# A change to a kernel

A Trainium2 kernel in raw Bass. Each change is traced through the code before it is run; then its result is given, and at the end why.

## The inputs

The reference program's inputs, by name, type and shape:

~~~text
x: float32 [2708, 256]
adj: float32 [2708, 2708]
L0_gnn_gat_W: float32 [3, 256, 256]
L0_gnn_gat_a: float32 [3, 512, 1]
L0_gnn_edge_Wih: float32 [768, 256]
L0_gnn_edge_Whh: float32 [768, 256]
L0_gnn_edge_bih: float32 [768]
L0_gnn_edge_bhh: float32 [768]
L0_gnn_node_Wih: float32 [768, 256]
L0_gnn_node_Whh: float32 [768, 256]
L0_gnn_node_bih: float32 [768]
L0_gnn_node_bhh: float32 [768]
L0_ffn_Wr: float32 [256, 8]
L0_ffn_br: float32 [8]
L0_ffn_W1: float32 [8, 256, 512]
L0_ffn_b1: float32 [8, 512]
L0_ffn_W2: float32 [8, 512, 256]
L0_ffn_b2: float32 [8, 256]
L0_ffn_gamma: float32 [256]
L0_ffn_beta: float32 [256]
~~~

## The kernel

This version passes the check below. Parts that the changes do not touch are left out, as marked.

~~~python
from contextlib import ExitStack
import concourse.bass as bass
from concourse import mybir
P = 128
N = 2708
D = 256
KD = D // P
NT = (N + P - 1) // P
NP = NT * P
HEADS = 3
NC2 = 2 * HEADS
ALPHA = 0.2
NEG_INF = -9000000000000000.0
LN_EPS = 1e-5
E = 8
F = 512
FT = F // P
TOP_K = 2
CAPACITY = float(-(-N * 5 // (4 * E)))
GB = 4
NG = (NT + GB - 1) // GB
GSIZE = [min(GB, NT - GB * g) for g in range(NG)]
CH = GB * P
NCH = NG
LAST = NCH - 1
# ... lines 26 to 35 left out
        self.eng, self.sem, self.n = eng, sem, 0
# ... lines 37 to 40 left out
def build(nc, x_in, adj_t, adj_n, diag_in, ident_in, notid_in, gat_wt_in, gat_w_in, gat_a_in,
          gru_w_in, gru_b_in, wr_in, br_in, w1_in, b1_in, w2_in, b2_in, gamma_in, beta_in, out):
    s_dram = nc.dram_tensor("supportT_scratch", (P, KD, NP), F32, kind="Internal").ap()
    es_dram = nc.dram_tensor("attentionT_scratch", (P, KD, NP), F32, kind="Internal").ap()
    h_dram = nc.dram_tensor("normedT_scratch", (P, KD, NP), F32, kind="Internal").ap()
    eminus_dram = nc.dram_tensor("eminus_scratch", (HEADS, NP), F32, kind="Internal").ap()
    with ExitStack() as keep:
        def sb(name, shape, dt, ctx=keep):
# ... lines 49 to 61 stand in the diff
            with ExitStack() as sums:
                shared["up"] = sb("up", [P, NT, 20], BF16, sums)
# ... lines 64 to 75 stand in the diff
    chain(dve.tensor_scalar(mean, mean, 0.5, None, ALU.mult))
    chain(dve.tensor_tensor(tmp, st[:, :, 1], st[:, :, 4], ALU.subtract))
    chain(dve.scalar_tensor_tensor(tmp, tmp, 0.25, tmp, ALU.mult, ALU.mult))
    chain(dve.tensor_tensor(var, st[:, :, 2], st[:, :, 5], ALU.add))
    chain(dve.scalar_tensor_tensor(var, var, 1.0 / D, tmp, ALU.mult, ALU.add))
def norm_stage(nc, sh, x_in, ident_in, notid_in, gat_wt_in, gat_a_in, h_dram):
    ident, h_mov, up, um = sh["ident"], sh["h_mov"], sh["up"], sh["um"]
    XC = [0, 6, 12, 18, NT]
    with ExitStack() as ctx:
        def sb(name, shape, dt):
            return ctx.enter_context(nc.sbuf_tensor(name, shape, dt))
        def sem(name):
            return ctx.enter_context(nc.semaphore(name))
# ... lines 89 to 100 left out
        psT = ctx.enter_context(nc.psum_tensor("n_psT", [P, 2, 512], F32))
        psV = ctx.enter_context(nc.psum_tensor("n_psV", [P, KD, 2, HEADS], F32))
        psU = ctx.enter_context(nc.psum_tensor("n_psU", [P, 512], F32))
        x_here = [sem(f"n_x_here{c}") for c in range(len(XC) - 1)]
        consts_here = sem("n_consts_here")
# ... lines 106 to 113 left out
        lo_done = sem("n_lo_done")
# ... lines 115 to 202 left out
        def _(pe):
# ... lines 204 to 229 left out
            pair(0, True)
            with pe.Fori(1, NT // 2) as i:
# ... lines 232 to 238 stand in the diff
        def sb(name, shape, dt):
            return ctx.enter_context(nc.sbuf_tensor(name, shape, dt))
        def sem(name):
            return ctx.enter_context(nc.semaphore(name))
# ... lines 243 to 255 left out
        psT = ctx.enter_context(nc.psum_tensor("s_psT", [P, 512], F32))
        psB = ctx.enter_context(nc.psum_tensor("s_psB", [P, 2, 512], F32))
        a_here = sem("s_a_here")
        diag_off = sem("s_diag_off")
        hi_done = sem("s_hi_done")
        lo_done = sem("s_lo_done")
        masks_done = sem("s_masks_done")
# ... lines 263 to 274 left out
        block = ctx.enter_context(nc.Block())
        @block.sync
        def _(sp):
# ... lines 278 to 283 stand in the diff
                pool.wait_ge(sT_done, t + 1)
                pool.dma_start(s_dram[:, :, bass.ds(t * P, P)], sT[:]).then_inc(sT_out, 16)
                pool.wait_ge(sT_out, 16 * (t + 1))
            with pool.Fori(0, NT) as t:
                store(t)
        @block.scalar
        def _(act):
            def split(t, u):
                act.wait_ge(diag_off, t + 1)
                if not isinstance(t, int) or t >= 2:
                    act.wait_ge(mains_done, t - 1)
                act.copy(hi[:, u], a_ring[:, u]).then_inc(hi_done, 1)
            def load(t, u):
                act.wait_ge(a_here, 16 * t)
                act.wait_ge(lo_done, t - 1)
                act.wait_ge(masks_done, t - 1)
                act.dma_start(a_ring[:, u], adj_t[t]).then_inc(a_here, 16)
# ... lines 301 to 377 left out
        def _(pe):
# ... lines 379 to 412 left out
            main(NT - 1, 1, lambda: post(NT - 2))
            post(NT - 1)
# ... lines 415 to 421 stand in the diff
    TR = 3
    SPI = 2 * HEADS
    LE = 3
    EE = 2
# ... lines 426 to 430 left out
    with ExitStack() as ctx:
        def sb(name, shape, dt):
            return ctx.enter_context(nc.sbuf_tensor(name, shape, dt))
        def sem(name):
            return ctx.enter_context(nc.semaphore(name))
        w_nat = sb("a_w", [P, SPI, NP], F32)
# ... lines 437 to 454 left out
        psW = ctx.enter_context(nc.psum_tensor("a_psW", [P, TR, 512], F32))
        psO = ctx.enter_context(nc.psum_tensor("a_psO", [P, 2, 512], F32))
# ... lines 457 to 463 stand in the diff
        diag_off = sem("a_diag_off")
        mask_done = sem("a_mask_done")
        logits_done = sem("a_logits_done")
        nmx_done = sem("a_nmx_done")
        exp_done = sem("a_exp_done")
        w_pool = sem("a_w_pool")
        w_dve = sem("a_w_dve")
        tr_done = sem("a_tr_done")
        hi_done = sem("a_hi_done")
        lo_done = sem("a_lo_done")
# ... lines 474 to 494 left out
        def loop(eng, body):
            body(0, False)
            with eng.Fori(1, ITERS - 1) as i:
                body(i, False)
# ... lines 499 to 507 stand in the diff
                if k % HEADS == HEADS - 1:
                    return
                pool.wait_ge(exp_done, SPI * i + k + 1)
                w = w_nat[:, k]
                pool.tensor_tensor(w, w, a_ring[:, k // HEADS], ALU.mult).then_inc(w_pool, 1)
            def store(t):
                pool.wait_ge(esT_done, t + 1)
                pool.dma_start(es_dram[:, :, bass.ds(t * P, P)], esT[:]).then_inc(esT_out, 16)
            def body(i, last):
                for k in range(SPI):
                    if not (last and k + EE >= SPI):
# ... lines 519 to 526 stand in the diff
        @block.scalar
        def _(act):
            act.dma_start(gw_raw, gat_w_in).then_inc(gw_here, 16)
            has_negatives = act.value_load(sh["negtot"][0:1, 0:1])
            act.wait_ge(gw_here, 16)
            act.copy(gw[:, :, :, 0:D], gw_raw).then_inc(gw_hi, 1)
            act.wait_ge(gw_lo, 1)
            def rare(i, k):
                s = SPI * i + k
                with act.If(has_negatives > 0):
                    at_least(act, rare_here, 16 * s)
                    at_least(act, tr_done, NG * (s - SPI + 2))
                    act.dma_start(w_nat[:, (k + 1) % SPI],
                                  eminus_dram[k % HEADS:k % HEADS + 1, :].to_broadcast([P, NP])).then_inc(rare_here, 16)
# ... lines 541 to 575 left out
            def load(t, u):
                act.wait_ge(a_here, 16 * t)
                act.wait_ge(w_pool, 2 * (t - 1))
                act.wait_ge(w_dve, t - 1)
                act.dma_start(a_ring[:, u], adj_n[t]).then_inc(a_here, 16)
# ... lines 581 to 619 left out
        def _(dve):
# ... lines 621 to 662 left out
            def weights(i, k, half):
                if half == 0:
                    dve.wait_ge(exp_done, SPI * i + k + 1)
                c = slice(half * HALF, (half + 1) * HALF)
                w = w_nat[:, k, c]
                ins = dve.tensor_tensor(w, w, a_ring[:, k // HEADS, c], ALU.mult)
                if half:
                    ins.then_inc(w_dve, 1)
# ... lines 671 to 731 left out
            masks(0, 0)
            for k in range(LE):
# ... lines 734 to 739 stand in the diff
            gather(STEPS - 1, SPI - 1)
            gT_half(STEPS - 1)
            es_sum(NT - 1)
        @block.tensor
        def _(pe):
            def transposes(i, k, gi):
                if gi == 0:
                    t = 2 * i + k // HEADS
                    if k % HEADS == HEADS - 1:
                        pe.wait_ge(w_dve, t + 1)
                    else:
                        pe.wait_ge(w_pool, 2 * t + k % HEADS + 1)
# ... lines 752 to 791 left out
            def body(i, last):
                for k in range(SPI):
                    s = SPI * i + k
                    before = k > 0 or not isinstance(i, int) or i > 0
# ... lines 796 to 809 left out
                transposes(0, 0, gi)
            loop(pe, body)
# ... lines 812 to 818 stand in the diff
        def sb(name, shape, dt):
            return ctx.enter_context(nc.sbuf_tensor(name, shape, dt))
        def sem(name):
# ... lines 822 to 828 stand in the diff
        brz = sb("r_brz", [P, 2, 2 * KD], F32)
        raw = sb("r_raw", [P, 2, 3, KD, CH], F32)
        v_hi = sb("r_hi", [P, 2, 3, KD, CH], F32R)
# ... lines 832 to 841 stand in the diff
        psZ = ctx.enter_context(nc.psum_tensor("r_psZ", [P, 2, 512], F32))
        psH = ctx.enter_context(nc.psum_tensor("r_psH", [P, 512], F32))
        psN = ctx.enter_context(nc.psum_tensor("r_psN", [P, 512], F32))
# ... lines 845 to 855 stand in the diff
        z_ready = sem("r_z_ready")
# ... lines 857 to 869 left out
        def positive(eng, s, v):
            if not isinstance(v, int) or v > 0:
                eng.wait_ge(s, v)
        def chunks(eng, body):
            body(0, WIDTHS[0])
            with eng.Fori(1, LAST) as c:
                body(c, CH)
# ... lines 877 to 901 stand in the diff
                k = UNITS * c + u
                act.wait_ge(r_ready, k + 1)
                positive(act, mix_done, k - 1)
                act.activation(r[:, u % 2, 0:w], psR[:, u % 2, 0:w], ACT.Sigmoid,
                               bias=brz[:, g, f:f + 1]).then_inc(r_done, 1)
                act.wait_ge(z_ready, k + 1)
                act.activation(z[:, u % 2, 0:w], psZ[:, u % 2, 0:w], ACT.Sigmoid,
                               bias=brz[:, g, KD + f:KD + f + 1]).then_inc(z_done, 1)
                act.wait_ge(t2_done, k + 1)
                positive(act, mix_done, k)
# ... lines 912 to 928 stand in the diff
                    load_after(c)
            def split_next(c):
                if isinstance(c, int):
# ... lines 932 to 950 left out
        def _(dve):
            dve.wait_ge(consts_here, 32)
# ... lines 953 to 964 stand in the diff
            def unit(c, u, w):
                g, f = u // KD, u % KD
                k = UNITS * c + u
                dve.wait_ge(r_done, k + 1)
                dve.wait_ge(h_ready, k + 1)
                dve.scalar_tensor_tensor(t1[:, 0:w], psH[:, 0:w], b[:, 2 * g + 1, 2 * KD + f:2 * KD + f + 1],
                                         r[:, u % 2, 0:w], ALU.add, ALU.mult).then_inc(t_step, 1)
                dve.wait_ge(t_step, k + 1)
                dve.wait_ge(n_ready, k + 1)
                positive(dve, n_done, k)
# ... lines 975 to 981 stand in the diff
                dve.wait_ge(mix_step, 3 * k + 2)
                if g == 0:
                    dve.tensor_tensor(total[:, f, 0:w], n[:, 0:w], t4[:, 0:w], ALU.add).then_inc(mix_step, 1)
                    dve.wait_ge(mix_step, 3 * k + 3)
                    dve.nop().then_inc(mix_done, 1)
                else:
                    dve.tensor_tensor(t3[:, 0:w], n[:, 0:w], t4[:, 0:w], ALU.add).then_inc(mix_step, 1)
                    dve.wait_ge(mix_step, 3 * k + 3)
                    dve.tensor_tensor(total[:, f, 0:w], total[:, f, 0:w], t3[:, 0:w], ALU.add).then_inc(mix_done, 1)
            def finish(c, tiles):
                for q in range(tiles):
                    t = GB * c + q
                    dve.wait_ge(tr_done, t + 1)
                    dve.scalar_tensor_tensor(x1[:, t], psX[:, q % 2, 0:D], diag[:, bass.ds(t, 1)], x[:, t],
# ... lines 996 to 1011 stand in the diff
            body(LAST, WIDTHS[LAST], 0)
# ... lines 1013 to 1019 stand in the diff
                for j, (g, m, k, a, v) in enumerate(terms):
                    last = pe.matmul(ps[:, 0:w], a[:, g, k, col:col + P], v[:, c % 2, m, k, 0:w],
                                     start=(j == 0), stop=(j == len(terms) - 1))
                return last
# ... lines 1024 to 1030 stand in the diff
                gate(psZ[:, u % 2], D + f * P, (ih, hh), c, w).then_inc(z_ready, 1)
                positive(pe, t_step, k)
                gate(psH, 2 * D + f * P, (hh,), c, w).then_inc(h_ready, 1)
                positive(pe, t2_done, k)
                gate(psN, 2 * D + f * P, (ih,), c, w).then_inc(n_ready, 1)
            def natural(c, tiles):
                pe.wait_ge(mix_done, UNITS * (c + 1))
                for q in range(tiles):
                    t = GB * c + q
                    if q >= 2:
                        pe.wait_ge(x1_done, t - 1)
                    for f in range(KD):
# ... lines 1043 to 1061 stand in the diff
        def sem(name):
            return ctx.enter_context(nc.semaphore(name))
# ... lines 1064 to 1067 left out
        xn = sb("f_xn", [P, NT, D], F32)
# ... lines 1069 to 1072 left out
        wr = sb("f_wr", [P, KD, E], F32)
        br = sb("f_br", [1, E], F32)
        row = sb("f_row", [1, 16, E], F32)
# ... lines 1076 to 1085 stand in the diff
        b2s = sb("f_b2s", [P, D], F32)
        gamma = sb("f_gamma", [P, D], F32)
        beta = sb("f_beta", [P, D], F32)
        hid = sb("f_hid", [P, 2, CH], F32)
# ... lines 1090 to 1095 stand in the diff
        var3 = sb("f_var3", [P, GB], F32)
        tmp3 = sb("f_tmp3", [P, GB], F32)
        std3 = sb("f_std3", [P, GB], F32)
        rstd3 = sb("f_rstd3", [P, GB], F32)
        psT = ctx.enter_context(nc.psum_tensor("f_psT", [P, 3, 512], F32))
        psO = ctx.enter_context(nc.psum_tensor("f_psO", [P, GB, 512], F32))
        psM = ctx.enter_context(nc.psum_tensor("f_psM", [P, 512], F32))
        consts_here = sem("f_consts_here")
# ... lines 1104 to 1115 left out
        wb_ready = sem("f_wb_ready")
        wb_done = sem("f_wb_done")
# ... lines 1118 to 1124 stand in the diff
        w2_hi_done = sem("f_w2_hi_done")
        w2_lo_done = sem("f_w2_lo_done")
        xb_done = sem("f_xb_done")
        x1b_done = sem("f_x1b_done")
        hid_ready = sem("f_hid_ready")
        gelu_done = sem("f_gelu_done")
# ... lines 1131 to 1137 stand in the diff
        s3_done = sem("f_s3_done")
        o_done = sem("f_o_done")
# ... lines 1140 to 1143 left out
        def positive(eng, s, v):
            if not isinstance(v, int) or v > 0:
                eng.wait_ge(s, v)
        @block.sync
        def _(sp):
# ... lines 1149 to 1160 stand in the diff
            pool.wait_ge(consts_here, 64)
            pool.wait_ge(xn_done, NT)
            pool.tensor_tensor(x1[:], x1[:], beta[:].rearrange("p (o d) -> p o d", o=1).to_broadcast([P, NT, D]),
                               ALU.add).then_inc(x1b_done, 1)
            pool.wait_ge(x1b_done, 1)
            def finish(c, tiles):
                pool.wait_ge(o_done, GB * c + tiles)
                g = gamma[:].rearrange("p (o d) -> p o d", o=1).to_broadcast([P, tiles, D])
                pool.tensor_tensor(o[:, 0:tiles], o[:, 0:tiles], g, ALU.mult).then_inc(og_done, 1)
                pool.wait_ge(og_done, c + 1)
                pool.tensor_tensor(o[:, 0:tiles], o[:, 0:tiles], x1[:, bass.ds(GB * c, tiles)],
                                   ALU.add).then_inc(oo_done, 1)
                pool.wait_ge(oo_done, c + 1)
                pool.dma_start(out[bass.ds(GB * c, tiles)].rearrange("t p d -> p t d"),
                               o[:, 0:tiles]).then_inc(stored, 16)
# ... lines 1176 to 1180 left out
        def _(act):
            act.wait_ge(var_done, 1)
            act.activation(tmp[:], var[:], ACT.Sqrt, bias=eps[:, 0:1]).then_inc(std_done, 1)
# ... lines 1184 to 1190 left out
            act.copy(wb[:], psM[:, 32:32 + TOP_K]).then_inc(wb_done, 1)
            for g in range(NG):
                for k in range(KD):
                    j = KD * g + k
                    n = GSIZE[g] * P
# ... lines 1196 to 1221 stand in the diff
            moments(dve, chain, stats, mean[:], var[:], tmp[:])
            dve.nop().then_inc(var_done, 1)
            dve.wait_ge(std_done, 1)
            chain(dve.reciprocal(rstd[:], tmp[:]))
            with dve.Fori(0, NT) as t:
                dve.tensor_scalar(xn[:, t], x1[:, t], mean[:, bass.ds(t, 1)], rstd[:, bass.ds(t, 1)],
                                  ALU.subtract, ALU.mult).then_inc(xn_done, 1)
            dve.wait_ge(consts_here, 64)
# ... lines 1230 to 1233 left out
            dve.tensor_scalar(col[:, 0:1], col[:, 0:1], -1.0, None, ALU.mult).then_inc(ex_need, 1)
# ... lines 1235 to 1247 left out
            dve.max_index(idx[:], row[:, 8], row[:, 7]).then_inc(idx_done, 1)
            dve.tensor_scalar(col[:, 4:5], row[:, 8, 0:1], -1.0, None, ALU.mult).then_inc(ex_need, 1)
            dve.wait_ge(ex_done, 3)
            chain(dve.reciprocal(col[:, 8:9], col[:, 5:6]))
            dve.tensor_scalar(row[:, 10, 0:TOP_K], row[:, 9, 0:TOP_K], col[:, 8:9], None, ALU.mult).then_inc(top_done, 1)
            for g in range(NG):
                for k in range(KD):
                    j = KD * g + k
                    n = GSIZE[g] * P
                    dve.wait_ge(x_hi_done, j + 1)
                    dve.tensor_tensor(xT_lo[:, k, g * CH:g * CH + n], psT[:, j % 3, 0:n],
# ... lines 1259 to 1317 stand in the diff
            for k in range(KD):
                for t in range(NT):
# ... lines 1320 to 1325 left out
            pe.wait_ge(consts_here, 64)
# ... lines 1327 to 1339 left out
            pe.wait_ge(top_done, 1)
            pe.matmul(psM[:, 32:32 + TOP_K], ones[0:1, :], row[:, 10, 0:TOP_K], start=True, stop=True).then_inc(wb_ready, 1)
# ... lines 1342 to 1353 stand in the diff
                for n, (k, a, v) in enumerate(terms):
                    last = pe.matmul(ps, a[:, x, k, cols], v[:, k, bass.ds(c * CH, w)],
                                     start=(n == 0), stop=(n == len(terms) - 1))
                last.then_inc(hid_ready, 1)
# ... lines 1358 to 1381 stand in the diff
    import numpy as np
    import concourse.bacc as bacc
# ... lines 1384 to 1430 left out
~~~

## The check

Each version is built for the chip and then run in the instruction-level simulator with its race detector on. The run must end, and the outputs must be finite and agree with the reference within bounds. A version can fail by a data race, a semaphore race, a deadlock, NaN or inf, wrong values, a read of memory that it has not written, or a refusal by the build. The simulator fills memory that was never written with NaN and refuses most reads of bytes that still belong to an earlier tile.

## Change 1, to the kernel above

~~~diff
--- before.py
+++ after.py
@@ -49,13 +49,16 @@
             return ctx.enter_context(nc.sbuf_tensor(name, shape, dt))
         ident = sb("ident", [P, P], F32)
         eps = sb("eps", [P, 1], F32)
+        a_ring = sb("a_ring", [P, 2, NP], F32)
+        adj_here = keep.enter_context(nc.semaphore("adj_here"))
+        gru_w_here = [keep.enter_context(nc.semaphore(f"gru_w_here{g}")) for g in range(4)]
         with ExitStack() as graph:
             shared = dict(
                 ident=ident, eps=eps,
                 notid=sb("notid", [P, P], F32, graph),
                 h_mov=sb("h_mov", [P, NT, 2 * D], F32R, graph),
                 logit=sb("logit", [P, HEADS, NP], F32, graph),
-                a_ring=sb("a_ring", [P, 2, NP], F32, graph),
+                a_ring=a_ring,
                 neg=sb("neg", [P, NT], F32, graph),
                 negtot=sb("negtot", [P, 1], U32, graph),
             )
@@ -64,12 +67,12 @@
                 shared["ones"] = sb("ones", [P, P], F32, sums)
                 shared["um"] = sb("um", [P, NT, 20], BF16, sums)
                 norm_stage(nc, shared, x_in, ident_in, notid_in, gat_wt_in, gat_a_in, h_dram)
-                support_stage(nc, shared, adj_t, s_dram, eminus_dram)
-            attention_stage(nc, shared, adj_n, gat_w_in, es_dram, eminus_dram)
+                support_stage(nc, shared, adj_t, s_dram, eminus_dram, adj_n, adj_here)
+            attention_stage(nc, shared, adj_n, adj_here, gat_w_in, es_dram, eminus_dram, gru_w_in, gru_w_here)
         x1 = sb("x1", [P, NT, D], F32)
         stats = sb("stats", [P, NT, 6], F32)
-        gru_stage(nc, ident, x1, stats, x_in, diag_in, gru_w_in, gru_b_in, s_dram, es_dram, h_dram)
-        ffn_stage(nc, ident, eps, x1, stats, wr_in, br_in, w1_in, b1_in, w2_in, b2_in,
+        gru_stage(nc, ident, a_ring, x1, stats, x_in, diag_in, gru_w_in, gru_w_here, gru_b_in, s_dram, es_dram, h_dram)
+        ffn_stage(nc, ident, eps, a_ring, x1, stats, wr_in, br_in, w1_in, b1_in, w2_in, b2_in,
                   gamma_in, beta_in, out)
 def moments(dve, chain, st, mean, var, tmp):
     chain(dve.tensor_tensor(mean, st[:, :, 1], st[:, :, 4], ALU.add))
@@ -232,7 +235,7 @@
                 pair(i, False)
 def eps_of(sh):
     return sh["eps"][:, 0:1]
-def support_stage(nc, sh, adj_t, s_dram, eminus_dram):
+def support_stage(nc, sh, adj_t, s_dram, eminus_dram, adj_n, adj_here):
     ident, ones, notid, h_mov, logit = sh["ident"], sh["ones"], sh["notid"], sh["h_mov"], sh["logit"]
     a_ring, up, um, neg = sh["a_ring"], sh["up"], sh["um"], sh["neg"]
     with ExitStack() as ctx:
@@ -278,6 +281,12 @@
             sp.dma_start(a_ring[:, 0], adj_t[0]).then_inc(a_here, 16)
             sp.wait_ge(a_here, 16)
             sp.dma_start(a_ring[:, 1], adj_t[1]).then_inc(a_here, 16)
+            for u in range(2):
+                sp.wait_ge(masks_done, NT - 1 + u)
+                sp.wait_ge(lo_done, NT - 1 + u)
+                if u:
+                    sp.wait_ge(adj_here, 16)
+                sp.dma_start(a_ring[:, u], adj_n[u]).then_inc(adj_here, 16)
         @block.gpsimd
         def _(pool):
             def store(t):
@@ -415,7 +424,7 @@
             pe.wait_ge(neg_here, 1)
             pe.wait_ge(bcast_done, NT)
             pe.matmul(psT[:, 256:257], ones[:], negsum[:], start=True, stop=True).then_inc(neg_all, 1)
-def attention_stage(nc, sh, adj_n, gat_w_in, es_dram, eminus_dram):
+def attention_stage(nc, sh, adj_n, a_here, gat_w_in, es_dram, eminus_dram, gru_w_in, gru_w_here):
     ident, notid, h_mov, logit, a_ring = sh["ident"], sh["notid"], sh["h_mov"], sh["logit"], sh["a_ring"]
     LT = 3
     WR = 4
@@ -457,7 +466,6 @@
         psG = ctx.enter_context(nc.psum_tensor("a_psG", [P, 512], F32))
         psE = ctx.enter_context(nc.psum_tensor("a_psE", [P, D], F32))
         psX = ctx.enter_context(nc.psum_tensor("a_psX", [P, 512], F32))
-        a_here = sem("a_a_here")
         gw_here = sem("a_gw_here")
         gw_hi = sem("a_gw_hi")
         gw_lo = sem("a_gw_lo")
@@ -499,9 +507,10 @@
             body(ITERS - 1, True)
         @block.sync
         def _(sp):
-            sp.dma_start(a_ring[:, 0], adj_n[0]).then_inc(a_here, 16)
-            sp.wait_ge(a_here, 16)
-            sp.dma_start(a_ring[:, 1], adj_n[1]).then_inc(a_here, 16)
+            sp.wait_ge(w_pool, 2 * NT)
+            sp.wait_ge(w_dve, NT)
+            for g in range(2):
+                sp.dma_start(landing(a_ring, g, 0, KD, 3 * D), gru_w_in[g]).then_inc(gru_w_here[g], 16)
         @block.gpsimd
         def _(pool):
             def weights(i, k):
@@ -519,8 +528,8 @@
                         weights(*later(i, k, EE))
                     if k % HEADS == HEADS - 1 and (k > HEADS or not isinstance(i, int) or i):
                         store(2 * i + k // HEADS - 1)
-            for k in range(EE):
-                weights(0, k)
+            pool.wait_ge(w_pool, 1)
+            weights(0, 1)
             loop(pool, body)
             store(NT - 1)
             pool.wait_ge(esT_out, 16 * NT)
@@ -734,6 +743,9 @@
                 logits(0, k, 0)
                 logits(0, k, 1)
                 maximum(0, k)
+                if k == 1:
+                    dve.wait_ge(exp_done, 1)
+                    dve.tensor_tensor(w_nat[:, 0], w_nat[:, 0], a_ring[:, 0], ALU.mult).then_inc(w_pool, 1)
             diagonal(0, 1)
             masks(0, 1)
             loop(dve, body)
@@ -812,7 +824,9 @@
             g_transposes(STEPS - 1)
             project(STEPS - 1, SPI - 1)
             es_transposes(NT - 1)
-def gru_stage(nc, ident, x1, stats, x_in, diag_in, gru_w_in, gru_b_in, s_dram, es_dram, h_dram):
+def landing(a_ring, u, start, k, m):
+    return a_ring[:, u, start:start + k * m].rearrange("p (k m) -> p k m", k=k)
+def gru_stage(nc, ident, a_ring, x1, stats, x_in, diag_in, gru_w_in, w_here, gru_b_in, s_dram, es_dram, h_dram):
     WIDTHS = [CH] * (NCH - 1) + [GSIZE[LAST] * P]
     UNITS = 4
     with ExitStack() as ctx:
@@ -822,7 +836,7 @@
             return ctx.enter_context(nc.semaphore(name))
         x = sb("r_x", [P, NT, D], F32)
         diag = sb("r_diag", [P, NT], F32)
-        w_raw = sb("r_w_raw", [P, 2, KD, 3 * D], F32)
+        w_raw = [landing(a_ring, g, 0, KD, 3 * D) for g in range(2)]
         w_hi = sb("r_w_hi", [P, 4, KD, 3 * D], F32R)
         w_lo = sb("r_w_lo", [P, 4, KD, 3 * D], F32R)
         b = sb("r_b", [P, 4, 3 * KD], F32)
@@ -832,10 +846,11 @@
         v_lo = sb("r_lo", [P, 2, 3, KD, CH], F32R)
         r = sb("r_r", [P, 2, CH], F32)
         z = sb("r_z", [P, 2, CH], F32)
-        t1 = sb("r_t1", [P, CH], F32)
-        t2 = sb("r_t2", [P, CH], F32)
-        n = sb("r_n", [P, CH], F32)
-        t3 = sb("r_t3", [P, CH], F32)
+        WSIZE = KD * 3 * D
+        t1 = a_ring[:, 0, WSIZE:WSIZE + CH]
+        t2 = a_ring[:, 0, WSIZE + CH:WSIZE + 2 * CH]
+        n = a_ring[:, 1, WSIZE:WSIZE + CH]
+        t3 = a_ring[:, 1, WSIZE + CH:WSIZE + 2 * CH]
         t4 = sb("r_t4", [P, CH], F32)
         total = sb("r_total", [P, KD, CH], F32)
         psR = ctx.enter_context(nc.psum_tensor("r_psR", [P, 2, 512], F32))
@@ -845,11 +860,11 @@
         psX = ctx.enter_context(nc.psum_tensor("r_psX", [P, 2, 512], F32))
         consts_here = sem("r_consts_here")
         x_here = sem("r_x_here")
-        w_here = [sem(f"r_w_here{g}") for g in range(4)]
         w_hi_done = sem("r_w_hi_done")
         w_lo_done = sem("r_w_lo_done")
         brz_done = sem("r_brz_done")
         raw_here = sem("r_raw_here")
+        att_here = sem("r_att_here")
         v_hi_done = sem("r_v_hi_done")
         v_lo_done = sem("r_v_lo_done")
         r_ready = sem("r_r_ready")
@@ -877,25 +892,28 @@
             body(LAST, WIDTHS[LAST])
         @block.sync
         def _(sp):
-            for g in range(4):
-                if g >= 2:
-                    sp.wait_ge(w_lo_done, g - 1)
-                sp.dma_start(w_raw[:, g % 2], gru_w_in[g]).then_inc(w_here[g], 16)
-                if g == 1:
-                    sp.dma_start(b[:], gru_b_in).then_inc(consts_here, 16)
-                    sp.dma_start(diag[:], diag_in).then_inc(consts_here, 16)
-                    sp.dma_start(x[:], x_in.rearrange("t p d -> p t d")).then_inc(x_here, 16)
+            sp.dma_start(b[:], gru_b_in).then_inc(consts_here, 16)
+            sp.dma_start(diag[:], diag_in).then_inc(consts_here, 16)
+            for g in range(2, 4):
+                sp.wait_ge(w_lo_done, g - 1)
+                sp.dma_start(w_raw[g % 2], gru_w_in[g]).then_inc(w_here[g], 16)
+            sp.wait_ge(w_here[3], 16)
+            sp.dma_start(x[:], x_in.rearrange("t p d -> p t d")).then_inc(x_here, 16)
         @block.scalar
         def _(act):
             def load(c, w):
-                positive(act, raw_here, 48 * c)
+                positive(act, raw_here, 32 * c)
+                positive(act, att_here, 16 * c)
                 positive(act, mix_done, UNITS * (c - 1))
-                for m, src in enumerate((s_dram, es_dram, h_dram)):
-                    act.dma_start(raw[:, c % 2, m, :, 0:w], src[:, :, bass.ds(c * CH, w)]).then_inc(raw_here, 16)
-            def split(c, w):
-                act.wait_ge(raw_here, 48 * (c + 1))
+                for m, (src, here) in enumerate(((s_dram, raw_here), (h_dram, raw_here), (es_dram, att_here))):
+                    act.dma_start(raw[:, c % 2, m, :, 0:w], src[:, :, bass.ds(c * CH, w)]).then_inc(here, 16)
+            def split(c, w, sources=range(3)):
                 positive(act, n_ready, UNITS * (c - 1))
-                for m in range(3):
+                for m in sources:
+                    if m == 0:
+                        act.wait_ge(raw_here, 32 * (c + 1))
+                    if m == 2:
+                        act.wait_ge(att_here, 16 * (c + 1))
                     act.copy(v_hi[:, c % 2, m, :, 0:w], raw[:, c % 2, m, :, 0:w]).then_inc(v_hi_done, 1)
             def unit(c, u, w):
                 g, f = u // KD, u % KD
@@ -912,17 +930,23 @@
                 act.activation(n[:, 0:w], t2[:, 0:w], ACT.Tanh,
                                bias=b[:, 2 * g, 2 * KD + f:2 * KD + f + 1]).then_inc(n_done, 1)
             load(0, WIDTHS[0])
-            for g in range(4):
+            def split_weights(g):
                 act.wait_ge(w_here[g], 16)
-                act.copy(w_hi[:, g], w_raw[:, g % 2]).then_inc(w_hi_done, 1)
-            load(1, WIDTHS[1])
+                act.copy(w_hi[:, g], w_raw[g % 2]).then_inc(w_hi_done, 1)
+            split_weights(0)
+            split_weights(1)
+            split(0, WIDTHS[0], (0, 1))
             act.wait_ge(brz_done, 1)
-            split(0, WIDTHS[0])
             def body(c, w):
                 first = isinstance(c, int) and c == 0
                 last = isinstance(c, int) and c == LAST
                 for u in range(UNITS):
                     unit(c, u, w)
+                    if u == 0 and first:
+                        split_weights(2)
+                        split_weights(3)
+                        split(0, WIDTHS[0], (2,))
+                        load(1, WIDTHS[1])
                     if u == 1 and not last:
                         split_next(c)
                 if not last:
@@ -953,12 +977,12 @@
             for g in range(2):
                 last = dve.tensor_tensor(brz[:, g], b[:, 2 * g, 0:2 * KD], b[:, 2 * g + 1, 0:2 * KD], ALU.add)
             last.then_inc(brz_done, 1)
-            for g in range(4):
+            def split_weights(g):
                 dve.wait_ge(w_hi_done, g + 1)
-                dve.tensor_tensor(w_lo[:, g], w_raw[:, g % 2], w_hi[:, g].bitcast(F32),
+                dve.tensor_tensor(w_lo[:, g], w_raw[g % 2], w_hi[:, g].bitcast(F32),
                                   ALU.subtract).then_inc(w_lo_done, 1)
-            def split(c, w):
-                for m in range(3):
+            def split(c, w, sources=range(3)):
+                for m in sources:
                     dve.wait_ge(v_hi_done, 3 * c + m + 1)
                     dve.tensor_tensor(v_lo[:, c % 2, m, :, 0:w], raw[:, c % 2, m, :, 0:w],
                                       v_hi[:, c % 2, m, :, 0:w].bitcast(F32), ALU.subtract).then_inc(v_lo_done, 1)
@@ -975,7 +999,7 @@
                 dve.tensor_tensor(t2[:, 0:w], psN[:, 0:w], t1[:, 0:w], ALU.add).then_inc(t2_done, 1)
                 dve.wait_ge(n_done, k + 1)
                 dve.wait_ge(z_done, k + 1)
-                hraw = raw[:, c % 2, 2, f, 0:w]
+                hraw = raw[:, c % 2, 1, f, 0:w]
                 dve.tensor_tensor(t3[:, 0:w], hraw, n[:, 0:w], ALU.subtract).then_inc(mix_step, 1)
                 dve.wait_ge(mix_step, 3 * k + 1)
                 dve.tensor_tensor(t4[:, 0:w], t3[:, 0:w], z[:, u % 2, 0:w], ALU.mult).then_inc(mix_step, 1)
@@ -996,16 +1020,23 @@
                                              ALU.mult, ALU.add).then_inc(x1_done, 1)
                     dve.wait_ge(x1_done, t + 1)
                     dve.bn_stats(stats[:, t], x1[:, t]).then_inc(st_done, 1)
-            split(0, WIDTHS[0])
-            dve.wait_ge(x_here, 16)
+            split_weights(0)
+            split_weights(1)
+            split(0, WIDTHS[0], (0, 1))
             def body(c, w, nxt):
-                if not (isinstance(c, int) and c == 0):
+                first = isinstance(c, int) and c == 0
+                if not first:
                     finish(c - 1, GB)
                 for u in range(UNITS):
                     unit(c, u, w)
+                    if u == 0 and first:
+                        split_weights(2)
+                        split_weights(3)
+                        split(0, WIDTHS[0], (2,))
                     if u == 1 and nxt:
                         split(c + 1, nxt)
             body(0, WIDTHS[0], WIDTHS[1])
+            dve.wait_ge(x_here, 16)
             with dve.Fori(1, LAST - 1) as c:
                 body(c, CH, CH)
             body(LAST - 1, WIDTHS[LAST - 1], WIDTHS[LAST])
@@ -1013,7 +1044,6 @@
             finish(LAST, GSIZE[LAST])
         @block.tensor
         def _(pe):
-            pe.wait_ge(w_lo_done, 4)
             def gate(ps, col, sources, c, w):
                 terms = [(g, m, k, a, v) for g, m in sources for k in range(KD)
                          for a, v in ((w_hi, v_hi), (w_hi, v_lo), (w_lo, v_hi))]
@@ -1024,7 +1054,7 @@
             def unit(c, u, w):
                 g, f = u // KD, u % KD
                 k = UNITS * c + u
-                ih, hh = (2 * g, g), (2 * g + 1, 2)
+                ih, hh = (2 * g, 2 * g), (2 * g + 1, 1)
                 positive(pe, r_done, k - 1)
                 gate(psR[:, u % 2], f * P, (ih, hh), c, w).then_inc(r_ready, 1)
                 positive(pe, z_done, k - 1)
@@ -1043,19 +1073,29 @@
                         last = pe.transpose(psX[:, q % 2, f * P:(f + 1) * P], total[:, f, q * P:(q + 1) * P], ident[:])
                     last.then_inc(tr_done, 1)
             def body(c, w):
+                first = isinstance(c, int) and c == 0
+                if first:
+                    pe.wait_ge(w_lo_done, 2)
+                pe.wait_ge(v_lo_done, 3 * c + 2)
+                unit(c, 0, w)
+                if not first:
+                    natural(c - 1, GB)
+                unit(c, 1, w)
+                if first:
+                    pe.wait_ge(w_lo_done, 4)
                 pe.wait_ge(v_lo_done, 3 * (c + 1))
-                unit(c, 0, w)
-                if not (isinstance(c, int) and c == 0):
-                    natural(c - 1, GB)
-                for u in range(1, UNITS):
+                for u in range(KD, UNITS):
                     unit(c, u, w)
             chunks(pe, body)
             natural(LAST, GSIZE[LAST])
-def ffn_stage(nc, ident, eps, x1, stats, wr_in, br_in, w1_in, b1_in, w2_in, b2_in,
+def ffn_stage(nc, ident, eps, a_ring, x1, stats, wr_in, br_in, w1_in, b1_in, w2_in, b2_in,
               gamma_in, beta_in, out):
     WIDTHS = [CH] * (NCH - 1) + [GSIZE[LAST] * P]
     ROWS_LAST = N - (NT - 1) * P
     EF = TOP_K * FT
+    BANK = [e % 3 for e in range(EF)]
+    AFTER = {1: (3,), 2: (4,), 3: (5,), 4: (6,), 5: (7,)}
+    AFTER_NEXT = {6: (0,), 7: (1, 2)}
     with ExitStack() as ctx:
         def sb(name, shape, dt):
             return ctx.enter_context(nc.sbuf_tensor(name, shape, dt))
@@ -1076,10 +1116,10 @@
         col = sb("f_col", [1, 16], F32)
         idx = sb("f_idx", [1, E], U32)
         wb = sb("f_wb", [P, TOP_K], F32)
-        w1r = sb("f_w1r", [P, TOP_K, KD, F], F32)
+        w1r = [landing(a_ring, k, 0, KD, F) for k in range(TOP_K)]
         w1_hi = sb("f_w1_hi", [P, TOP_K, KD, F], F32R)
         w1_lo = sb("f_w1_lo", [P, TOP_K, KD, F], F32R)
-        w2r = sb("f_w2r", [P, TOP_K, FT, D], F32)
+        w2r = [landing(a_ring, k, KD * F, FT, D) for k in range(TOP_K)]
         w2 = sb("f_w2", [P, EF, 2 * D], F32R)
         b1 = sb("f_b1", [P, TOP_K, FT], F32)
         b2 = sb("f_b2", [P, TOP_K, D], F32)
@@ -1090,6 +1130,7 @@
         hid_hi = sb("f_hid_hi", [P, EF, CH], F32R)
         hid_lo = sb("f_hid_lo", [P, EF, CH], F32R)
         y = sb("f_y", [P, GB, D], F32)
+        y_low = sb("f_y_low", [P, GB, D], F32)
         o = sb("f_o", [P, GB, D], F32)
         st = sb("f_st", [P, GB, 6], F32)
         mean3 = sb("f_mean3", [P, GB], F32)
@@ -1118,7 +1159,9 @@
         xt_done = sem("f_xt_done")
         x_hi_done = sem("f_x_hi_done")
         x_lo_done = sem("f_x_lo_done")
-        w_here = [sem(f"f_w_here{k}") for k in range(TOP_K)]
+        w1_here = [sem(f"f_w1_here{k}") for k in range(TOP_K)]
+        w2_here = [sem(f"f_w2_here{k}") for k in range(TOP_K)]
+        b_here = sem("f_b_here")
         w1_hi_done = sem("f_w1_hi_done")
         w1_lo_done = sem("f_w1_lo_done")
         w2_scaled = sem("f_w2_scaled")
@@ -1131,7 +1174,8 @@
         h_hi_done = sem("f_h_hi_done")
         h_lo_done = sem("f_h_lo_done")
         out_ready = sem("f_out_ready")
-        y_step = sem("f_y_step")
+        y_high_done = sem("f_y_high_done")
+        y_low_done = sem("f_y_low_done")
         y_done = sem("f_y_done")
         v3_step = sem("f_v3_step")
         v3_done = sem("f_v3_done")
@@ -1149,12 +1193,13 @@
             for dst, src in ((wr, wr_in), (br, br_in), (gamma, gamma_in), (beta, beta_in)):
                 sp.dma_start(dst[:], src).then_inc(consts_here, 16)
             sp.wait_ge(idx_done, 1)
-            for k in range(TOP_K):
-                e = sp.value_load(idx[0:1, k:k + 1], min_val=0, max_val=E - 1)
-                sp.dma_start(w1r[:, k], w1_in[e]).then_inc(w_here[k], 16)
-                sp.dma_start(w2r[:, k], w2_in[e]).then_inc(w_here[k], 16)
-                sp.dma_start(b1[:, k], b1_in[e]).then_inc(w_here[k], 16)
-                sp.dma_start(b2[:, k], b2_in[e]).then_inc(w_here[k], 16)
+            chosen = [sp.value_load(idx[0:1, k:k + 1], min_val=0, max_val=E - 1) for k in range(TOP_K)]
+            for k, e in enumerate(chosen):
+                sp.dma_start(b1[:, k], b1_in[e]).then_inc(b_here, 16)
+                sp.dma_start(w1r[k], w1_in[e]).then_inc(w1_here[k], 16)
+                sp.dma_start(w2r[k], w2_in[e]).then_inc(w2_here[k], 16)
+            for k, e in enumerate(chosen):
+                sp.dma_start(b2[:, k], b2_in[e]).then_inc(b_here, 16)
         @block.gpsimd
         def _(pool):
             pool.memset(ones[:], 1.0).then_inc(ones_set, 1)
@@ -1196,26 +1241,38 @@
                     act.wait_ge(xt_done, j + 1)
                     act.copy(xT_hi[:, k, g * CH:g * CH + n], psT[:, j % 3, 0:n]).then_inc(x_hi_done, 1)
             for k in range(TOP_K):
-                act.wait_ge(w_here[k], 64)
-                act.copy(w1_hi[:, k], w1r[:, k]).then_inc(w1_hi_done, 1)
+                act.wait_ge(w1_here[k], 16)
+                act.copy(w1_hi[:, k], w1r[k]).then_inc(w1_hi_done, 1)
                 act.wait_ge(w2_scaled, k + 1)
-                act.copy(w2[:, k * FT:(k + 1) * FT, 0:D], w2r[:, k]).then_inc(w2_hi_done, 1)
+                act.copy(w2[:, k * FT:(k + 1) * FT, 0:D], w2r[k]).then_inc(w2_hi_done, 1)
+            act.wait_ge(b_here, 32 * TOP_K)
+            def low_half(c, w):
+                act.wait_ge(out_ready, EF * (c + 1))
+                positive(act, y_high_done, c)
+                act.copy(y_low[:, 0:w // P], psO[:, 0:w // P, D:2 * D]).then_inc(y_low_done, 1)
+            def deviation(c, w):
+                act.wait_ge(v3_done, c + 1)
+                act.activation(std3[:, 0:w // P], var3[:, 0:w // P], ACT.Sqrt, bias=eps[:, 0:1]).then_inc(s3_done, 1)
             def chunk(c, w):
                 for e in range(EF):
                     j = EF * c + e
                     act.wait_ge(hid_ready, j + 1)
                     positive(act, h_lo_done, j - 1)
-                    act.activation(hid[:, e % 2, 0:w], psT[:, e % 2, 0:w], ACT.Gelu,
+                    act.activation(hid[:, e % 2, 0:w], psT[:, BANK[e], 0:w], ACT.Gelu,
                                    bias=b1[:, e // FT, e % FT:e % FT + 1]).then_inc(gelu_done, 1)
                     act.wait_ge(gelu_done, j + 1)
                     positive(act, out_ready, EF * (c - 1) + e + 1)
                     act.copy(hid_hi[:, e, 0:w], hid[:, e % 2, 0:w]).then_inc(h_hi_done, 1)
-                act.wait_ge(v3_done, c + 1)
-                act.activation(std3[:, 0:w // P], var3[:, 0:w // P], ACT.Sqrt, bias=eps[:, 0:1]).then_inc(s3_done, 1)
+                    if e == 0 and not (isinstance(c, int) and c == 0):
+                        low_half(c - 1, CH)
+                    if e == 4 and not (isinstance(c, int) and c == 0):
+                        deviation(c - 1, CH)
             chunk(0, WIDTHS[0])
             with act.Fori(1, LAST) as c:
                 chunk(c, CH)
             chunk(LAST, WIDTHS[LAST])
+            low_half(LAST, WIDTHS[LAST])
+            deviation(LAST, WIDTHS[LAST])
         @block.vector
         def _(dve):
             chain = Chain(dve, dve_step)
@@ -1259,59 +1316,80 @@
                                       xT_hi[:, k, g * CH:g * CH + n].bitcast(F32), ALU.subtract).then_inc(x_lo_done, 1)
             dve.wait_ge(wb_done, 1)
             for k in range(TOP_K):
-                dve.wait_ge(w_here[k], 64)
-                dve.tensor_scalar(w2r[:, k], w2r[:, k], wb[:, k:k + 1], None, ALU.mult).then_inc(w2_scaled, 1)
                 dve.wait_ge(w1_hi_done, k + 1)
-                dve.tensor_tensor(w1_lo[:, k], w1r[:, k], w1_hi[:, k].bitcast(F32), ALU.subtract).then_inc(w1_lo_done, 1)
+                dve.tensor_tensor(w1_lo[:, k], w1r[k], w1_hi[:, k].bitcast(F32), ALU.subtract).then_inc(w1_lo_done, 1)
+                dve.wait_ge(w2_here[k], 16)
+                dve.tensor_scalar(w2r[k], w2r[k], wb[:, k:k + 1], None, ALU.mult).then_inc(w2_scaled, 1)
                 dve.wait_ge(w2_hi_done, k + 1)
-                dve.tensor_tensor(w2[:, k * FT:(k + 1) * FT, D:2 * D], w2r[:, k],
+                dve.tensor_tensor(w2[:, k * FT:(k + 1) * FT, D:2 * D], w2r[k],
                                   w2[:, k * FT:(k + 1) * FT, 0:D].bitcast(F32), ALU.subtract).then_inc(w2_lo_done, 1)
+            dve.wait_ge(b_here, 32 * TOP_K)
             chain(dve.tensor_scalar(b2s[:], b2[:, 0], wb[:, 0:1], None, ALU.mult))
             chain(dve.scalar_tensor_tensor(b2s[:], b2[:, 1], wb[:, 1:2], b2s[:], ALU.mult, ALU.add))
-            def chunk(c, w):
-                tiles = w // P
-                for e in range(EF):
-                    j = EF * c + e
-                    dve.wait_ge(h_hi_done, j + 1)
-                    dve.tensor_tensor(hid_lo[:, e, 0:w], hid[:, e % 2, 0:w], hid_hi[:, e, 0:w].bitcast(F32),
-                                      ALU.subtract).then_inc(h_lo_done, 1)
-                    if e < tiles:
-                        t = GB * c + e
-                        dve.tensor_tensor(xn[:, t], xn[:, t], b2s[:], ALU.add).then_inc(xb_done, 1)
-                dve.wait_ge(out_ready, EF * (c + 1))
+            def low_part(c, e, w):
+                j = EF * c + e
+                dve.wait_ge(h_hi_done, j + 1)
+                dve.tensor_tensor(hid_lo[:, e, 0:w], hid[:, e % 2, 0:w], hid_hi[:, e, 0:w].bitcast(F32),
+                                  ALU.subtract).then_inc(h_lo_done, 1)
+            def bias(c, e, tiles):
+                if e < tiles:
+                    t = GB * c + e
+                    dve.tensor_tensor(xn[:, t], xn[:, t], b2s[:], ALU.add).then_inc(xb_done, 1)
+            def high_half(c, tiles):
+                dve.wait_ge(y_low_done, c + 1)
+                dve.tensor_tensor(y[:, 0:tiles], psO[:, 0:tiles, 0:D], y_low[:, 0:tiles],
+                                  ALU.add).then_inc(y_high_done, 1)
+            def add_bias(c, tiles):
+                dve.wait_ge(y_high_done, c + 1)
                 dve.wait_ge(xb_done, GB * c + tiles)
+                dve.tensor_tensor(y[:, 0:tiles], y[:, 0:tiles], xn[:, bass.ds(GB * c, tiles)],
+                                  ALU.add).then_inc(y_done, 1)
+            def statistics(c, tiles):
+                dve.wait_ge(y_done, c + 1)
                 for q in range(tiles):
-                    t = GB * c + q
-                    dve.tensor_tensor(y[:, q], psO[:, q, 0:D], xn[:, t], ALU.add).then_inc(y_step, 1)
-                    dve.wait_ge(y_step, t + 1)
-                    dve.tensor_tensor(y[:, q], psO[:, q, D:2 * D], y[:, q], ALU.add).then_inc(y_done, 1)
-                for q in range(tiles):
-                    dve.wait_ge(y_done, GB * c + q + 1)
                     last = dve.bn_stats(st[:, q], y[:, q])
                 last.then_inc(v3_step, 1)
-                dve.wait_ge(v3_step, 6 * c + 1)
+                dve.wait_ge(v3_step, 4 * c + 1)
                 s_, m_, v_, p_ = st[:, 0:tiles], mean3[:, 0:tiles], var3[:, 0:tiles], tmp3[:, 0:tiles]
                 dve.tensor_tensor(m_, s_[:, :, 1], s_[:, :, 4], ALU.add)
                 dve.tensor_tensor(p_, s_[:, :, 1], s_[:, :, 4], ALU.subtract)
                 dve.tensor_tensor(v_, s_[:, :, 2], s_[:, :, 5], ALU.add).then_inc(v3_step, 1)
-                dve.wait_ge(v3_step, 6 * c + 2)
+                dve.wait_ge(v3_step, 4 * c + 2)
                 dve.tensor_scalar(m_, m_, 0.5, None, ALU.mult)
                 dve.scalar_tensor_tensor(p_, p_, 0.25, p_, ALU.mult, ALU.mult).then_inc(v3_step, 1)
-                dve.wait_ge(v3_step, 6 * c + 3)
+                dve.wait_ge(v3_step, 4 * c + 3)
                 dve.scalar_tensor_tensor(v_, v_, 1.0 / D, p_, ALU.mult, ALU.add).then_inc(v3_done, 1)
+            def normalise(c, tiles):
                 dve.wait_ge(s3_done, c + 1)
                 dve.reciprocal(rstd3[:, 0:tiles], std3[:, 0:tiles]).then_inc(v3_step, 1)
-                dve.wait_ge(v3_step, 6 * c + 4)
+                dve.wait_ge(v3_step, 4 * c + 4)
                 positive(dve, stored, 16 * c)
                 for q in range(tiles):
                     dve.tensor_scalar(o[:, q], y[:, q], mean3[:, q:q + 1], rstd3[:, q:q + 1],
                                       ALU.subtract, ALU.mult).then_inc(o_done, 1)
-                dve.wait_ge(o_done, GB * c + tiles)
-                dve.nop().then_inc(v3_step, 2)
+            def chunk(c, w):
+                first = isinstance(c, int) and c == 0
+                for e in range(EF):
+                    low_part(c, e, w)
+                    if not first:
+                        if e == 0:
+                            high_half(c - 1, GB)
+                        if e == 1:
+                            add_bias(c - 1, GB)
+                        if e == 2:
+                            statistics(c - 1, GB)
+                        if e == 5:
+                            normalise(c - 1, GB)
+                    bias(c, e, w // P)
             chunk(0, WIDTHS[0])
             with dve.Fori(1, LAST) as c:
                 chunk(c, CH)
             chunk(LAST, WIDTHS[LAST])
+            tiles = GSIZE[LAST]
+            high_half(LAST, tiles)
+            add_bias(LAST, tiles)
+            statistics(LAST, tiles)
+            normalise(LAST, tiles)
         @block.tensor
         def _(pe):
             pe.wait_ge(ones_set, 1)
@@ -1342,12 +1420,13 @@
             for j in range(3, KD * NG):
                 x_transposes(j)
             pe.wait_ge(x_lo_done, KD * NG)
-            pe.wait_ge(w1_lo_done, TOP_K)
-            pe.wait_ge(w2_lo_done, TOP_K)
             def hidden(c, e, w):
-                j = EF * c + e
-                positive(pe, gelu_done, j - 1)
-                ps = psT[:, e % 2, 0:w]
+                if e >= 3:
+                    pe.wait_ge(gelu_done, EF * c + e - 2)
+                elif not isinstance(c, int) or c:
+                    before = max(b for b in range(EF) if BANK[b] == BANK[e])
+                    pe.wait_ge(gelu_done, EF * (c - 1) + before + 1)
+                ps = psT[:, BANK[e], 0:w]
                 x = e // FT
                 cols = slice(e % FT * P, (e % FT + 1) * P)
                 terms = [(k, a, v) for k in range(KD) for a, v in ((w1_hi, xT_hi), (w1_hi, xT_lo), (w1_lo, xT_hi))]
@@ -1358,24 +1437,34 @@
             def output(c, e, w):
                 pe.wait_ge(h_lo_done, EF * c + e + 1)
                 if e == 0:
-                    positive(pe, y_done, GB * c)
+                    positive(pe, y_high_done, c)
                 for q in range(w // P):
                     cols = slice(q * P, (q + 1) * P)
                     pe.matmul(psO[:, q, :], hid_hi[:, e, cols], w2[:, e, :], start=(e == 0), stop=False)
                     last = pe.matmul(psO[:, q, 0:D], hid_lo[:, e, cols], w2[:, e, 0:D], start=False,
                                      stop=(e == EF - 1))
                 last.then_inc(out_ready, 1)
-            def chunk(c, w):
-                hidden(c, 0, w)
-                hidden(c, 1, w)
+            def chunk(c, w, nxt):
+                first = isinstance(c, int) and c == 0
                 for e in range(EF):
+                    if first and e % FT == 0:
+                        pe.wait_ge(w2_lo_done, e // FT + 1)
                     output(c, e, w)
-                    if e + 2 < EF:
-                        hidden(c, e + 2, w)
-            chunk(0, WIDTHS[0])
-            with pe.Fori(1, LAST) as c:
-                chunk(c, CH)
-            chunk(LAST, WIDTHS[LAST])
+                    for h in AFTER.get(e, ()):
+                        if first and h == FT:
+                            pe.wait_ge(w1_lo_done, 2)
+                        hidden(c, h, w)
+                    if nxt:
+                        for h in AFTER_NEXT.get(e, ()):
+                            hidden(c + 1, h, nxt)
+            pe.wait_ge(w1_lo_done, 1)
+            for e in range(3):
+                hidden(0, e, WIDTHS[0])
+            chunk(0, WIDTHS[0], WIDTHS[1])
+            with pe.Fori(1, LAST - 1) as c:
+                chunk(c, CH, CH)
+            chunk(LAST - 1, CH, WIDTHS[LAST])
+            chunk(LAST, WIDTHS[LAST], 0)
 def kernel(x, adj, L0_gnn_gat_W, L0_gnn_gat_a, L0_gnn_edge_Wih, L0_gnn_edge_Whh, L0_gnn_edge_bih, L0_gnn_edge_bhh,
            L0_gnn_node_Wih, L0_gnn_node_Whh, L0_gnn_node_bih, L0_gnn_node_bhh, L0_ffn_Wr, L0_ffn_br, L0_ffn_W1,
            L0_ffn_b1, L0_ffn_W2, L0_ffn_b2, L0_ffn_gamma, L0_ffn_beta):
~~~

### Trace

1. Hunks in order.
- Build: `a_ring` moves from `graph` to `keep`; `adj_here` and four `gru_w_here` semaphores become global.
- Support: SP loads `adj_n[0]` and `adj_n[1]` into `a_ring`.
- Attention: local `a_here` becomes a parameter, SP prefetches GRU weights into `a_ring`, and DVE performs the first weights product, incrementing `w_pool`.
- GRU: `w_raw`, `t1`, `t2`, `n`, `t3` become views of `a_ring`. Sources are reordered to s, h, es with a new `att_here`. Weights 2 and 3 and source 2 are split after unit 0.
- FFN: `w1r`, `w2r` become views; `w_here` is divided; `y_low` and `y_high_done` are new; `psT` uses three banks; chunk c-1's tail runs inside chunk c.

2. Bounds of the views. NT=22, NP=2816. GRU weights take 2·768=1536 elements; `t1` and `n` end at 2048, `t2` and `t3` at 2560. FFN `w1r` covers 0..1024 and `w2r` 1024..2048. All lie below 2816 and none overlap.

3. Space. GRU in bytes: x1, x and a_ring 3·22528=67584; w_hi and w_lo 49152; raw, v_hi, v_lo 73728; r and z 8192; t4 2048; total 4096; ident, stats, diag, b, brz, eps 1260. The sum is 206060. The Trainium skill's SBUF page gives about 208 KiB usable, 212992. It fits. The FFN grows by 22528−16384+4096=10240; its visible buffers come to about 202000 bytes, with lines 1069-1072 out of view (the two xT tensors are counted from their uses). No overflow appears.

4. Can the support prefetch overwrite a live tile? Slot 0's last tile is 20, and SP waits `masks_done` and `lo_done` at 21; slot 1's is tile 21, with waits at 22. These are the conditions `load` uses (t-1 before reusing tile t-2's slot), and `lo_done` follows the ACT copy. `adj_here` reaches 16 before the second DMA, so each value has one producer. In attention, `act.wait_ge(a_here, 16 * t)` at t=2 asks 32, which both prefetches supply.

5. First attention weights. DVE waits `exp_done` 1 after `maximum(0, 1)`, multiplies `w_nat[:, 0]` and increments `w_pool` to 1. Can Pool's increment meet the wait for 1? No: `pool.wait_ge(w_pool, 1)` precedes Pool's first product, so 1 comes only from DVE and 2 from Pool's k=1. PE's wait `2 * t + k % HEADS + 1` is 1 for k=0, as before. Could `exp_done` 1 need later DVE work? ACT first waits `gw_lo`; the printed DVE tail after this point has no such step, and logits and maximum of step 0 are already issued. ACT's exp lines are left out; the printed lines show no cycle.

6. GRU weight prefetch. SP waits `w_pool` 44 and `w_dve` 22, the totals over 22 tiles, so every product reading `a_ring` is over; masks and logits precede exp, which precedes the products. Each DMA has its own semaphore, awaited by `act.wait_ge(w_here[g], 16)`. The later SP loads of g=2 and 3 wait `w_lo_done` 1 and 2; the DVE subtraction is the last reader of its slot. `t1` and the others occupy other columns, so those DMAs do not touch them.

7. GRU source renumbering. m=0 is s, m=1 is h, m=2 is es. PE takes `(2 * g, 2 * g)` and `(2 * g + 1, 1)`: g=0 uses s and h, g=1 uses es and h. `hraw` takes index 1. Consistent. `raw_here` gets 32 per chunk and `att_here` 16, and `load` waits for the previous totals, so shared counts cannot mix chunks.

8. GRU chunk 0 order. ACT: weights 0,1, sources 0,1, brz, unit 0, weights 2,3, source 2, load 1, unit 1. DVE matches: weights 0,1, sources 0,1, unit 0, weights 2,3, source 2, unit 1. PE waits `w_lo_done` 2 and `v_lo_done` 2, issues units 0 and 1 (both g=0), then waits 4 and 3. Unit 0 needs nothing later, so no cycle. ACT's split of chunk 1 waits `raw_here` 64, which load 1 just issued. Middle chunk c=2: PE waits 8 then 9; the DVE splits ran during chunk 1. `x_here` is awaited before `body(1)`, whose `finish(0)` is the first reader of x.

9. FFN loading. `b_here` receives four DMAs, 64, equal to `32 * TOP_K`. DVE writes `w1_lo` after ACT's `w1_hi`, scales `w2r` after `w2_here`, ACT copies after `w2_scaled`, DVE subtracts after `w2_hi_done`. PE awaits `w1_lo_done` 1 before hidden 0..2, 2 before hidden 4, and `w2_lo_done` 1 and 2 before outputs 0 and 4. Expert 0 serves e=0..3, so no part is read early.

10. `psT` banks are 0,1,2,0,1,2,0,1. Hidden e=3 waits gelu count 8c+1, the reader of e=0. For next-chunk e=0,1,2 `before` is 6,7,5, the last users of those banks. PE's order is 0,1,2, then 3..7 after outputs 1..5, then next 0 after output 6 and next 1,2 after output 7, so `hid_ready` counts ascend. PE's trips are 0, 1..3, 4, 5; ACT's and DVE's 0, 1..4, 5. All give six chunks.

11. Is there a cycle in the deferred tail? At c=1, e=0: ACT's `low_half(0)` waits `out_ready` 8; PE's output(0,7) needs only `low_part(0,7)`, which DVE has issued. DVE `high_half(0)` follows `y_low_done` 1; PE's output(1,0) waits `y_high_done` 1, so `psO` is not overwritten and ACT and DVE read its banks in turn. ACT `deviation(0)` after e=4 waits `v3_done` 1; DVE statistics run after `low_part(1,2)`, which needs ACT only through e=2. DVE normalise follows `low_part(1,5)`, whose ACT copy comes after deviation. No cycle.

12. The removed wait `dve.wait_ge(o_done, GB * c + tiles)` and the nop's +2. Now `v3_step` gains 3 in statistics and 1 in normalise, 4 per chunk: waits 4c+1..4c+4 agree. Could `high_half(c)` overwrite `y` while `normalise(c-1)` reads it? `y_low_done` c+1 follows ACT, which follows PE's output(c,7), which follows `low_part(c,7)`, a DVE instruction after that normalise; the Trainium skill's PSUM page calls VectorE a strict FIFO queue, though it does not spell out reads of finished neighbours. `y_low` is guarded by `y_high_done` c, `var3` by `s3_done`, `o` by `stored`. `m_` completes behind the increment awaited at 4c+3.

13. New operand legality. `high_half` has one PSUM input and one SBUF input, which the VectorE rule permits; ACT copies fp32 from PSUM to SBUF. Last chunk: tiles=2, `xb_done` wait is 20+2=22, which chunk 5's two biases bring about.

14. Weighing: no fault is found. The riskiest new access is the overlay of `a_ring`, closed by SP's `w_pool` 2·NT and `w_dve` NT waits; next is `y`'s reuse, closed by the `y_low_done` chain. Unseen lines in ACT's attention body leave some risk. The forecast is a pass.

Verdict before the run: it passes the check (chance of passing: 83 in 100).

### Result

The version passed the check.

## Why change 1 passed

A near version failed with a data race:

~~~text
PsumBankConflict: PSUM bank conflict (core 0): DVE READ(f_psO) and the earlier Activation READ(f_psO) both use PSUM bank 3, partitions 0-31, and nothing orders them: the earlier instruction is Activation instruction #1082 and engine DVE is only synchronized with Activation instructions through #1081.
Prior Instruction I-6778 : ACT TensorCopy wait:S[f_y_done]>=R[Activation_tmp_6768] out=[dt.float32@f_y_low_set:[[1024, 128], [1, 1024]]] in=[dt.float32@f_psO_set+256:[[2048, 128], [512, 4], [1, 256]]]  update:S[f_y_low_done]++1
[cut]
~~~

From that version to this one:

~~~diff
--- before.py
+++ after.py
@@ -1249,5 +1249,5 @@
             def low_half(c, w):
                 act.wait_ge(out_ready, EF * (c + 1))
-                positive(act, y_done, c)
+                positive(act, y_high_done, c)
                 act.copy(y_low[:, 0:w // P], psO[:, 0:w // P, D:2 * D]).then_inc(y_low_done, 1)
             def deviation(c, w):
@@ -1337,12 +1337,12 @@
                     dve.tensor_tensor(xn[:, t], xn[:, t], b2s[:], ALU.add).then_inc(xb_done, 1)
             def high_half(c, tiles):
-                dve.wait_ge(out_ready, EF * (c + 1))
+                dve.wait_ge(y_low_done, c + 1)
+                dve.tensor_tensor(y[:, 0:tiles], psO[:, 0:tiles, 0:D], y_low[:, 0:tiles],
+                                  ALU.add).then_inc(y_high_done, 1)
+            def add_bias(c, tiles):
+                dve.wait_ge(y_high_done, c + 1)
                 dve.wait_ge(xb_done, GB * c + tiles)
-                dve.tensor_tensor(y[:, 0:tiles], psO[:, 0:tiles, 0:D], xn[:, bass.ds(GB * c, tiles)],
-                                  ALU.add).then_inc(y_high_done, 1)
-            def sum_halves(c, tiles):
-                dve.wait_ge(y_high_done, c + 1)
-                dve.wait_ge(y_low_done, c + 1)
-                dve.tensor_tensor(y[:, 0:tiles], y[:, 0:tiles], y_low[:, 0:tiles], ALU.add).then_inc(y_done, 1)
+                dve.tensor_tensor(y[:, 0:tiles], y[:, 0:tiles], xn[:, bass.ds(GB * c, tiles)],
+                                  ALU.add).then_inc(y_done, 1)
             def statistics(c, tiles):
                 dve.wait_ge(y_done, c + 1)
@@ -1376,5 +1376,5 @@
                             high_half(c - 1, GB)
                         if e == 1:
-                            sum_halves(c - 1, GB)
+                            add_bias(c - 1, GB)
                         if e == 2:
                             statistics(c - 1, GB)
@@ -1388,5 +1388,5 @@
             tiles = GSIZE[LAST]
             high_half(LAST, tiles)
-            sum_halves(LAST, tiles)
+            add_bias(LAST, tiles)
             statistics(LAST, tiles)
             normalise(LAST, tiles)
@@ -1439,5 +1439,4 @@
                 if e == 0:
                     positive(pe, y_high_done, c)
-                    positive(pe, y_low_done, c)
                 for q in range(w // P):
                     cols = slice(q * P, (q + 1) * P)
~~~

The tightest place is `psO`. Each output tile fills one PSUM bank: ACT's `low_half` reads columns `D:2 * D`, DVE's `high_half` reads `0:D`. The columns are disjoint but the bank and partitions are the same. The Trainium skill's PSUM page decides the case: two different engines may not access one bank and quadrant at the same time, reads against reads included.

In the near version `high_half` began with `dve.wait_ge(out_ready, EF * (c + 1))`, the condition ACT also waited on, so PE's last matmul released both readers. The message names that pair: a DVE read of `f_psO` and Activation #1082, whose input is `f_psO_set+256` and whose update is `f_y_low_done`, both in bank 3, with DVE synchronized only through #1081. The wait for `y_low_done` came later, in `sum_halves`.

Here `dve.wait_ge(y_low_done, c + 1)` stands before the `psO` read, so ACT's copy has completed first. DVE's read then increments `y_high_done`, and PE's first output matmul of the next chunk waits for it. That single wait now covers both readers, so dropping PE's wait on `y_low_done` is sound. ACT's next `low_half` needs `out_ready` from those later matmuls, so the readers cannot meet across chunks either.

The trace in hindsight. The forecast was right. Step 11 decided it: `high_half(0)` follows `y_low_done` 1, `output(1,0)` waits `y_high_done` 1, so ACT and DVE read the banks in turn. That is the order the near version lacked. Step 14 ranked the `a_ring` overlay and the reuse of `y` above it.

Recounted: 206060 bytes in the GRU stage, 4 increments of `v3_step` per chunk, `xb_done` 22 and the bank order 0,1,2,0,1,2,0,1 all agree with the code.

Step 5 rested partly on left-out ACT lines, step 4 on those producing `lo_done` and `masks_done`, and step 3 on an FFN total with lines out of view. The pass settles these doubts for the check; those of steps 4 and 5 it does not settle for the chip.

To carry over. When the evacuation of one PSUM bank and quadrant is split between ScalarE and VectorE, check that one engine's read waits for the other's completion: disjoint columns, or a shared wait on the matmul, do not keep the two apart.
